# MLP layers reworked: PSUM banks and the ScalarE/VectorE shares alternate by batch tile, and layer 1 starts with the bottom features

A Trainium2 kernel in raw Bass, reviewed for correctness before it was run.

## The reference

~~~python
import numpy as np
import jax
import jax.numpy as jnp
def _softmax(x, axis=-1):
    return jax.nn.softmax(x, axis=axis)
def _gelu(x):
    return jax.nn.gelu(x, approximate=True)
def _silu(x):
    return jax.nn.silu(x)
def _sigmoid(x):
    return jax.nn.sigmoid(x)
def _layernorm(x, axis=-1, eps=1e-05):
    m = jnp.mean(x, axis=axis, keepdims=True)
    v = jnp.var(x, axis=axis, keepdims=True)
    return (x - m) / jnp.sqrt(v + eps)
def _scatter_add(tgt, idx, src, axis=0):
    return tgt.at[idx].add(src)
def _segment_sum(src, seg, n):
    return jax.ops.segment_sum(src, seg, n)
kernel_name = 'mk_dlrm_tower_d1_rec_r8_5defe3'
def setup_inputs(seed: int=0):
    np.random.seed(seed)
    _w = jnp.asarray
    def _rec_inputs():
        import jax
        import jax.numpy as jnp
        _tk = jax.random.key(seed)
        ids = jnp.stack([jax.random.randint(jax.random.fold_in(_tk, 200 + f), (512,), 0, v, jnp.int32) for f, v in enumerate([125000, 12500, 1000, 12500, 12500, 1000, 12500, 12500, 1250, 1000, 12500, 1000, 1250, 1000, 1250, 12500, 1250, 12500, 1000, 1250, 1000, 1250, 1000, 1000, 1250, 1250])], axis=1)
        tbl_0 = 0.05 * jax.random.normal(jax.random.fold_in(_tk, 500 + 0), (125000, 128), jnp.float32)
        tbl_1 = 0.05 * jax.random.normal(jax.random.fold_in(_tk, 500 + 1), (12500, 128), jnp.float32)
        tbl_2 = 0.05 * jax.random.normal(jax.random.fold_in(_tk, 500 + 2), (1000, 128), jnp.float32)
        tbl_3 = 0.05 * jax.random.normal(jax.random.fold_in(_tk, 500 + 3), (12500, 128), jnp.float32)
        tbl_4 = 0.05 * jax.random.normal(jax.random.fold_in(_tk, 500 + 4), (12500, 128), jnp.float32)
        tbl_5 = 0.05 * jax.random.normal(jax.random.fold_in(_tk, 500 + 5), (1000, 128), jnp.float32)
        tbl_6 = 0.05 * jax.random.normal(jax.random.fold_in(_tk, 500 + 6), (12500, 128), jnp.float32)
        tbl_7 = 0.05 * jax.random.normal(jax.random.fold_in(_tk, 500 + 7), (12500, 128), jnp.float32)
        tbl_8 = 0.05 * jax.random.normal(jax.random.fold_in(_tk, 500 + 8), (1250, 128), jnp.float32)
        tbl_9 = 0.05 * jax.random.normal(jax.random.fold_in(_tk, 500 + 9), (1000, 128), jnp.float32)
        tbl_10 = 0.05 * jax.random.normal(jax.random.fold_in(_tk, 500 + 10), (12500, 128), jnp.float32)
        tbl_11 = 0.05 * jax.random.normal(jax.random.fold_in(_tk, 500 + 11), (1000, 128), jnp.float32)
        tbl_12 = 0.05 * jax.random.normal(jax.random.fold_in(_tk, 500 + 12), (1250, 128), jnp.float32)
        tbl_13 = 0.05 * jax.random.normal(jax.random.fold_in(_tk, 500 + 13), (1000, 128), jnp.float32)
        tbl_14 = 0.05 * jax.random.normal(jax.random.fold_in(_tk, 500 + 14), (1250, 128), jnp.float32)
        tbl_15 = 0.05 * jax.random.normal(jax.random.fold_in(_tk, 500 + 15), (12500, 128), jnp.float32)
        tbl_16 = 0.05 * jax.random.normal(jax.random.fold_in(_tk, 500 + 16), (1250, 128), jnp.float32)
        tbl_17 = 0.05 * jax.random.normal(jax.random.fold_in(_tk, 500 + 17), (12500, 128), jnp.float32)
        tbl_18 = 0.05 * jax.random.normal(jax.random.fold_in(_tk, 500 + 18), (1000, 128), jnp.float32)
        tbl_19 = 0.05 * jax.random.normal(jax.random.fold_in(_tk, 500 + 19), (1250, 128), jnp.float32)
        tbl_20 = 0.05 * jax.random.normal(jax.random.fold_in(_tk, 500 + 20), (1000, 128), jnp.float32)
        tbl_21 = 0.05 * jax.random.normal(jax.random.fold_in(_tk, 500 + 21), (1250, 128), jnp.float32)
        tbl_22 = 0.05 * jax.random.normal(jax.random.fold_in(_tk, 500 + 22), (1000, 128), jnp.float32)
        tbl_23 = 0.05 * jax.random.normal(jax.random.fold_in(_tk, 500 + 23), (1000, 128), jnp.float32)
        tbl_24 = 0.05 * jax.random.normal(jax.random.fold_in(_tk, 500 + 24), (1250, 128), jnp.float32)
        tbl_25 = 0.05 * jax.random.normal(jax.random.fold_in(_tk, 500 + 25), (1250, 128), jnp.float32)
        _rk = jax.random.fold_in(_tk, 7)
        r_bottom_output = -0.000520686 + 1.00062 * jax.random.normal(jax.random.fold_in(_rk, 101), (512, 128), jnp.float32)
        W_top1 = 0.0456912 * jax.random.normal(jax.random.fold_in(_tk, 801), (479, 512), jnp.float32)
        W_top2 = 0.0441942 * jax.random.normal(jax.random.fold_in(_tk, 802), (512, 256), jnp.float32)
        W_top3 = 0.0625 * jax.random.normal(jax.random.fold_in(_tk, 803), (256, 1), jnp.float32)
        b_top1 = jnp.zeros((512,), jnp.float32)
        b_top2 = jnp.zeros((256,), jnp.float32)
        return (r_bottom_output, ids, tbl_0, tbl_1, tbl_2, tbl_3, tbl_4, tbl_5, tbl_6, tbl_7, tbl_8, tbl_9, tbl_10, tbl_11, tbl_12, tbl_13, tbl_14, tbl_15, tbl_16, tbl_17, tbl_18, tbl_19, tbl_20, tbl_21, tbl_22, tbl_23, tbl_24, tbl_25, W_top1, b_top1, W_top2, b_top2, W_top3)
    r_bottom_output, ids, tbl_0, tbl_1, tbl_2, tbl_3, tbl_4, tbl_5, tbl_6, tbl_7, tbl_8, tbl_9, tbl_10, tbl_11, tbl_12, tbl_13, tbl_14, tbl_15, tbl_16, tbl_17, tbl_18, tbl_19, tbl_20, tbl_21, tbl_22, tbl_23, tbl_24, tbl_25, W_top1, b_top1, W_top2, b_top2, W_top3 = _rec_inputs()
    def _L0_rec_setup():
        import jax, jax.numpy as jnp
        import numpy as np
        NUM_FEATURES = 27
        _TRIU_I, _TRIU_J = np.triu_indices(NUM_FEATURES, k=1)
        key = jax.random.key(seed)
        k1, k2 = jax.random.split(key)
        bottom_output = jax.random.normal(k1, (2048, 128), dtype=jnp.float32)
        embeddings = jax.random.normal(k2, (2048, 26, 128), dtype=jnp.float32)
        return {'bottom_output': bottom_output, 'embeddings': embeddings}
    _L0_rec_all = _L0_rec_setup()
    _L0_rec_in = {k: v for k, v in _L0_rec_all.items() if k in ()}
    del _L0_rec_all
    return {'r_bottom_output': r_bottom_output, 'ids': ids, 'tbl_0': tbl_0, 'tbl_1': tbl_1, 'tbl_2': tbl_2, 'tbl_3': tbl_3, 'tbl_4': tbl_4, 'tbl_5': tbl_5, 'tbl_6': tbl_6, 'tbl_7': tbl_7, 'tbl_8': tbl_8, 'tbl_9': tbl_9, 'tbl_10': tbl_10, 'tbl_11': tbl_11, 'tbl_12': tbl_12, 'tbl_13': tbl_13, 'tbl_14': tbl_14, 'tbl_15': tbl_15, 'tbl_16': tbl_16, 'tbl_17': tbl_17, 'tbl_18': tbl_18, 'tbl_19': tbl_19, 'tbl_20': tbl_20, 'tbl_21': tbl_21, 'tbl_22': tbl_22, 'tbl_23': tbl_23, 'tbl_24': tbl_24, 'tbl_25': tbl_25, 'W_top1': W_top1, 'b_top1': b_top1, 'W_top2': W_top2, 'b_top2': b_top2, 'W_top3': W_top3}
def reference(r_bottom_output, ids, tbl_0, tbl_1, tbl_2, tbl_3, tbl_4, tbl_5, tbl_6, tbl_7, tbl_8, tbl_9, tbl_10, tbl_11, tbl_12, tbl_13, tbl_14, tbl_15, tbl_16, tbl_17, tbl_18, tbl_19, tbl_20, tbl_21, tbl_22, tbl_23, tbl_24, tbl_25, W_top1, b_top1, W_top2, b_top2, W_top3):
    import jax
    import jax.numpy as jnp
    def _L0_rec_ref(bottom_output, embeddings):
        import jax, jax.numpy as jnp
        import numpy as np
        NUM_FEATURES = 27
        _TRIU_I, _TRIU_J = np.triu_indices(NUM_FEATURES, k=1)
        all_emb = jnp.concatenate([bottom_output[:, None, :], embeddings], axis=1)
        gram = jnp.einsum('bfd,bgd->bfg', all_emb, all_emb)
        return gram[:, _TRIU_I, _TRIU_J]
    e = jnp.stack([tbl_0[ids[:, 0]], tbl_1[ids[:, 1]], tbl_2[ids[:, 2]], tbl_3[ids[:, 3]], tbl_4[ids[:, 4]], tbl_5[ids[:, 5]], tbl_6[ids[:, 6]], tbl_7[ids[:, 7]], tbl_8[ids[:, 8]], tbl_9[ids[:, 9]], tbl_10[ids[:, 10]], tbl_11[ids[:, 11]], tbl_12[ids[:, 12]], tbl_13[ids[:, 13]], tbl_14[ids[:, 14]], tbl_15[ids[:, 15]], tbl_16[ids[:, 16]], tbl_17[ids[:, 17]], tbl_18[ids[:, 18]], tbl_19[ids[:, 19]], tbl_20[ids[:, 20]], tbl_21[ids[:, 21]], tbl_22[ids[:, 22]], tbl_23[ids[:, 23]], tbl_24[ids[:, 24]], tbl_25[ids[:, 25]]], axis=1)
    z = _L0_rec_ref(r_bottom_output, e)
    z = z.reshape(z.shape[0], -1)
    h = jnp.concatenate([z, r_bottom_output], axis=1)
    h = jnp.maximum(h @ W_top1 + b_top1, 0.0)
    h = jnp.maximum(h @ W_top2 + b_top2, 0.0)
    y = h @ W_top3
    return y
_drawn_inputs = setup_inputs
def setup_inputs(seed=0):
    import zlib
    import numpy as np
    out = dict(_drawn_inputs(seed))
    spreads = {'b_top1': (0.0, 0.1), 'b_top2': (0.0, 0.1)}
    factors = {}
    for name, (base, spread) in spreads.items():
        noise = np.random.default_rng([zlib.crc32(name.encode()), seed]).standard_normal(out[name].shape)
        drawn = base * np.exp(spread * noise) if base else spread * noise
        out[name] = jnp.asarray(drawn.astype(out[name].dtype))
    for name, factor in factors.items():
        out[name] = (out[name] * factor).astype(out[name].dtype)
    return out
~~~

## The kernel before

This version passed the check below.

~~~python
from contextlib import ExitStack
import concourse.bass as bass
from concourse import mybir
FP32 = mybir.dt.float32
FP32R = mybir.dt.float32r
INT32 = mybir.dt.int32
ALU = mybir.AluOpType
ACT = mybir.ActivationFunctionType
def feature_slots(small, first_half, F):
    always = [f for f in range(1, F) if f not in small]
    return [0] + always + small[first_half:] + small[:first_half]
def triangle(F, CH):
    rows = [F - 1 - CH * m for m in range(F // CH)]
    return rows, [sum(rows[:m]) for m in range(len(rows))]
def dlrm_program(nc, bottom_t, ids, ids_t, tables, small, first_half, w1_pairs, w1_bottom, b1, W2, b2, W3, y_out):
    P = 128
    D, B = bottom_t.shape
    TABLES = len(tables)
    F = TABLES + 1
    TILES = B // P
    FS = 32
    GS = P // FS
    GROUPS = P // GS
    H1, H2 = W2.shape
    N1, N2 = H1 // P, H2 // P
    NR = 8
    Q = tables[small[0] - 1].shape[0] // NR
    assert all(tables[f - 1].shape[0] == NR * Q for f in small)
    PLAIN = 1
    HB = B // 2
    TH = TILES // 2
    lookups = [(0, j) for j in range(first_half)]
    lookups += [(1, j) for j in (*range(PLAIN, len(small)), *range(PLAIN))]
    LK = len(lookups)
    half_done = [first_half - 1, LK - 1]
    def splits(q):
        return q >= PLAIN and lookups[q][1] not in [j for _, j in lookups[PLAIN:q]]
    def splits_by(q):
        return sum(splits(i) for i in range(q + 1))
    loads = [q for q in range(LK) if q < PLAIN or splits(q)]
    WB = 5
    def split_no(j):
        return next(splits_by(q) for q in range(PLAIN, LK) if lookups[q][1] == j)
    PB = first_half - PLAIN
    def parts(j):
        return (split_no(j) - 1) % PB
    def by_act(q):
        return 1 + q % 2 if splits(q) else 2
    def chunks_a(q):
        return sum(by_act(i) for i in range(q))
    def chunks_v(q):
        return NR * q - chunks_a(q)
    RA, RV = 6, 20
    RI = 5
    slots = feature_slots(small, first_half, F)
    slot_of = {f: s for s, f in enumerate(slots)}
    TU = 4
    def gathered(t):
        return slots[1:F - (first_half if t < TH else len(small))]
    def xunits(t):
        g = gathered(t)
        return [g[i:i + TU] for i in range(0, len(g), TU)]
    place = {f: k for k, f in enumerate(gathered(0))}
    GB = 4
    GU = 2 * GB
    NG = GROUPS // GU
    last = TILES - 1
    FR = 3
    CH = 3
    rows, first_row = triangle(F, CH)
    KZ = sum(rows)
    PACKS = len(rows)
    WEIGHTS = 6
    def xposes(t, u0=0, u1=F):
        return [("xpose", t, u) for u in range(u0, min(u1, len(xunits(t))))]
    def grams(t):
        return [("gram", NG * t + v) for v in range(NG)]
    def smalls(q0, q1):
        return [("small", q) for q in range(q0, q1)]
    def woven(steps, others, start=0):
        out = []
        others = list(others)
        for n, x in enumerate(steps[:-1]):
            out.append(x)
            if n >= start and others:
                out.append(others.pop(0))
        return out + others + steps[-1:]
    def named(text):
        kinds = {"s": "small", "g": "gram", "h": "high part", "l": "low part", "p": "one-hot", "a": "layer 1", "b": "layer 2", "c": "layer 3"}
        return [("xpose", int(w[1]), int(w[2])) if w[0] == "x" else (kinds[w[0]], int(w[1:])) for w in text.split()]
    plan = named("""p0 p1 h1 l1 h2 p2 l2 h3 s0 p3 l3 h4 s1 p4 l4 s2 x00 p5 s3 x01 h5 l5 p6 s4 x02 h6 l6 s5 x03 x04 s6
g0 p7 g1 x10 p8 g2 g3 x11 s7 p9 s8 p10 s9 x12 p11 s10 x13 a0 p12 s11 x14 b0 g4 x20 c0 h13 p13 l13 s12 g5 h14 p14 l14 g6 x21 g7 s13 x22 s14 x23 x24 x30
g8 g9 g10 g11 a1 x31 x32 b1 x33 x34 c1 g12 g13 g14 g15 a2 b2 c2 a3 b3 c3""")
    xsteps = [x for x in plan if x[0] in ("small", "xpose")]
    def copier(x):
        return "dve" if x[0] == "xpose" and x[1] and x[2] % 2 else "act"
    def copies_by(engine, x):
        return sum(copier(y) == engine for y in xsteps[:xsteps.index(x) + 1])
    def fills(x):
        return sum(y[0] != "small" for y in xsteps[:xsteps.index(x) + 1])
    ctx = ExitStack()
    with ctx:
        def sb(name, shape, dt=FP32):
            return ctx.enter_context(nc.sbuf_tensor(name, shape, dt))
        def pb(name, shape):
            return ctx.enter_context(nc.psum_tensor(name, shape, FP32))
        def sem(name):
            return ctx.enter_context(nc.semaphore(name))
        idx = sb("idx", [P, TILES, TABLES], INT32)
        ident = sb("ident", [P, P])
        row_int = sb("row_int", [P, NR], INT32)
        row = sb("row", [P, NR])
        minus_row = sb("minus_row", [P, NR])
        feat = sb("feat", [P, 2, len(gathered(0)), D])
        whole = sb("whole", [Q, WB, NR, D])
        hi = sb("hi", [Q, PB, NR, D], FP32R)
        lo = sb("lo", [Q, PB, NR, D], FP32R)
        ids_all = sb("ids_all", [Q, RI, HB], INT32)
        distance = sb("distance", [Q, HB])
        onehot_a = sb("onehot_a", [Q, RA, HB], FP32R)
        onehot_v = sb("onehot_v", [Q, RV, HB], FP32R)
        featT = sb("featT", [D, FR * P, FS])
        bottomT = sb("bottomT", [D, B])
        z = sb("z", [F, F, P])
        zT = sb("zT", [P, 2, CH, P])
        w1z = sb("w1z", [KZ, CH, H1])
        w1b = sb("w1b", [D, H1])
        w2 = sb("w2", [P, N1, H2])
        w3 = sb("w3", [P, N2])
        b1c = sb("b1c", [P, N1])
        b2c = sb("b2c", [P, N2])
        h1 = sb("h1", [P, N1, P])
        h2 = sb("h2", [P, N2, P])
        y = sb("y", [1, B])
        psX = [pb(f"psX{i}", [P, TU, P]) for i in range(2)]
        psG = [pb(f"psG{i}", [P, 2, 512]) for i in range(2)]
        psL = [pb(f"psL{i}", [P, 4, P]) for i in range(2)]
        idx_in = sem("idx_in")
        bottom_in = sem("bottom_in")
        rows_in = [[sem(f"rows_in_{t}_{u}") for u in range(len(xunits(t)))] for t in range(TILES)]
        whole_in = [sem(f"whole_in_{i}") for i in range(WB)]
        ids_in = [sem(f"ids_in_{i}") for i in range(RI)]
        weights_in = sem("weights_in")
        ident_zeroed = sem("ident_zeroed")
        ident_made = sem("ident_made")
        row_numbered = sem("row_numbered")
        row_made = sem("row_made")
        minus_row_made = sem("minus_row_made")
        pads_zeroed = sem("pads_zeroed")
        hi_made = sem("hi_made")
        lo_made = sem("lo_made")
        distance_made = sem("distance_made")
        onehot_a_made = sem("onehot_a_made")
        onehot_v_made = sem("onehot_v_made")
        onehot_a_used = sem("onehot_a_used")
        onehot_v_used = sem("onehot_v_used")
        xfilled = sem("xfilled")
        xcopied_a = sem("xcopied_a")
        xcopied_v = sem("xcopied_v")
        gram_done = sem("gram_done")
        zcopied_a = sem("zcopied_a")
        zcopied_v = sem("zcopied_v")
        packed = [sem(f"packed_{i}") for i in range(2)]
        packed_by_pool = sem("packed_by_pool")
        l1_done = sem("l1_done")
        h1_a = sem("h1_a")
        h1_v = sem("h1_v")
        l2_done = sem("l2_done")
        h2_a = sem("h2_a")
        h2_v = sem("h2_v")
        l3_done = sem("l3_done")
        y_made = sem("y_made")
        y_out_done = sem("y_out_done")
        xcopied = {"act": xcopied_a, "dve": xcopied_v}
        block = ctx.enter_context(nc.Block())
        def gram_block(n, s):
            v = psG[n % 2][FS * s:FS * s + F, :, 0:GB * GS * F]
            return v.rearrange("i k (g s j) -> i s j k g", g=GB, s=GS)[:, s]
        def z_block(n, s):
            b0 = GS * GU * (n % NG)
            v = z[:, :, b0:b0 + GS * GU].rearrange("i j (k g s) -> i s j k g", k=2, s=GS)
            return v[:, s]
        def tileT(t):
            b0 = P * ((t + 1) % FR)
            return featT[:, b0:b0 + P, :]
        def pack(eng, t, m, done):
            eng.dma_start(zT[first_row[m]:first_row[m] + rows[m], t % 2, :, :],
                          z[CH * m + 1:F, CH * m:CH * m + CH, :]).then_inc(done, 16)
        POOL_PACKS = 3
        @block.sync
        def _(sp):
            def load_ids(q):
                h, j = lookups[q]
                if q >= RI:
                    sp.wait_ge(onehot_a_made, chunks_a(q - RI + 1))
                    sp.wait_ge(onehot_v_made, chunks_v(q - RI + 1))
                sp.dma_start(ids_all[:, q % RI], ids_t[small[j] - 1:small[j], HB * h:HB * (h + 1)].to_broadcast([Q, HB])
                             ).then_inc(ids_in[q % RI], 16)
            def load_small(q):
                l = loads.index(q)
                if l >= WB:
                    before = loads[l - WB]
                    if before < PLAIN:
                        sp.wait_ge(onehot_a_used, chunks_a(before + 1))
                        sp.wait_ge(onehot_v_used, chunks_v(before + 1))
                    else:
                        sp.wait_ge(lo_made, splits_by(before))
                sp.dma_start(whole[:, l % WB], tables[small[lookups[q][1]] - 1].rearrange("(q r) d -> q r d", r=NR)
                             ).then_inc(whole_in[l % WB], 16)
            sp.dma_start(idx[:], ids.rearrange("(t p) f -> p t f", p=P)).then_inc(idx_in, 16)
            for q in range(WB):
                load_ids(q)
                load_small(q)
            sp.dma_start(bottomT[:], bottom_t).then_inc(bottom_in, 16)
            WEIGHT_LOADS = [
                (w1z[:], w1_pairs.rearrange("(c p) n -> p c n", c=CH)),
                (w1b[:], w1_bottom),
                (w2[:], W2.rearrange("(k p) n -> p k n", p=P)),
                (w3[:], W3.rearrange("(k p) o -> p (k o)", p=P)),
                (b1c[:], b1.rearrange("(k p) -> p k", p=P)),
                (b2c[:], b2.rearrange("(k p) -> p k", p=P)),
            ]
            WEIGHTS_AFTER = first_half
            def pack_tile(t):
                sp.wait_ge(zcopied_a, 2 * NG * (t + 1))
                sp.wait_ge(zcopied_v, 2 * NG * (t + 1))
                if t >= 2:
                    sp.wait_ge(l1_done, N1 * (t - 1))
                for m in range(POOL_PACKS if t == last else 0, PACKS):
                    pack(sp, t, m, packed[t % 2])
            for kind, *at in plan:
                if kind == "one-hot":
                    q, = at
                    if q + RI < LK:
                        load_ids(q + RI)
                    if q + 3 in loads[WB:]:
                        load_small(q + 3)
                    if q == WEIGHTS_AFTER:
                        with nc.allow_non_contiguous_dma(reason="a bias or a weight column over partitions"):
                            for dst, src in WEIGHT_LOADS:
                                sp.dma_start(dst, src).then_inc(weights_in, 16)
                elif kind == "gram" and at[0] % NG == NG - 1:
                    pack_tile(at[0] // NG)
            sp.wait_ge(y_made, TILES)
            sp.dma_start(y_out.rearrange("b o -> o b"), y[0:1, :]).then_inc(y_out_done, 16)
            sp.wait_ge(y_out_done, 16)
        @block.gpsimd
        def _(pool):
            nc.gpsimd.memset(ident[:], 0.0).then_inc(ident_zeroed, 1)
            nc.gpsimd.iota(row_int[:], pattern=[[1, NR]], base=0, channel_multiplier=NR).then_inc(row_numbered, 1)
            pool.wait_ge(ident_zeroed, 1)
            nc.gpsimd.affine_select(out=ident[:], in_=ident[:], compare_op=ALU.not_equal, fill=1.0, base=0,
                                    pattern=[[-1, P]], channel_multiplier=1).then_inc(ident_made, 1)
            pool.wait_ge(idx_in, 16)
            for t in range(TILES):
                for u, unit in enumerate(xunits(t)):
                    if t >= 2:
                        pool.wait_ge(xfilled, fills(("xpose", t - 2, u)))
                    for f in unit:
                        nc.gpsimd.indirect_dma_start(
                            feat[:, t % 2, place[f], :], None, tables[f - 1],
                            bass.IndirectOffsetOnAxis(idx[:, t, f - 1:f], 0)).then_inc(rows_in[t][u], 16)
            pool.wait_ge(zcopied_a, 2 * NG * TILES)
            pool.wait_ge(zcopied_v, 2 * NG * TILES)
            pool.wait_ge(l1_done, N1 * (last - 1))
            for m in range(POOL_PACKS):
                pack(pool, last, m, packed_by_pool)
        @block.tensor
        def _(pe):
            def x_free(n):
                if n >= 2:
                    before = xsteps[n - 2]
                    pe.wait_ge(xcopied[copier(before)], copies_by(copier(before), before))
            def look_up(n, q):
                x_free(n)
                h, j = lookups[q]
                out = psX[n % 2][:, 0:TH, :].rearrange("d t b -> d (t b)")
                if q < PLAIN:
                    pe.wait_ge(whole_in[q % WB], 16)
                else:
                    pe.wait_ge(hi_made, split_no(j))
                    pe.wait_ge(lo_made, split_no(j))
                ca = by_act(q)
                for r in range(NR):
                    if r < ca:
                        k = chunks_a(q) + r
                        onehot, made, used = onehot_a[:, k % RA, :], onehot_a_made, onehot_a_used
                    else:
                        k = chunks_v(q) + r - ca
                        onehot, made, used = onehot_v[:, k % RV, :], onehot_v_made, onehot_v_used
                    pe.wait_ge(made, k + 1)
                    if q < PLAIN:
                        done = nc.tensor.matmul(out, whole[:, q % WB, r, :], onehot.bitcast(FP32),
                                                start=(r == 0), stop=(r == NR - 1))
                    else:
                        nc.tensor.matmul(out, hi[:, parts(j), r, :], onehot, start=(r == 0), stop=False)
                        done = nc.tensor.matmul(out, lo[:, parts(j), r, :], onehot, start=False, stop=(r == NR - 1))
                    done.then_inc(used, 1)
            def transpose(n, t, u):
                x_free(n)
                pe.wait_ge(rows_in[t][u], 16 * len(xunits(t)[u]))
                for k, f in enumerate(xunits(t)[u]):
                    done = nc.tensor.transpose(psX[n % 2][:, k, :], feat[:, t % 2, place[f], :], ident[:])
                done.then_inc(xfilled, 1)
            def gram(n):
                t, v = n // NG, n % NG
                if v == 0:
                    newest = ("xpose", t, len(xunits(t)) - 1)
                    pe.wait_ge(xcopied_a, max(copies_by("act", newest),
                                              copies_by("act", ("small", half_done[t // TH]))))
                    if copies_by("dve", newest):
                        pe.wait_ge(xcopied_v, copies_by("dve", newest))
                if n == 0:
                    pe.wait_ge(pads_zeroed, 1)
                if n >= 2:
                    pe.wait_ge(zcopied_a, 2 * (n - 1))
                    pe.wait_ge(zcopied_v, 2 * (n - 1))
                for g in range(GU):
                    b = GS * (GU * v + g)
                    four = tileT(t)[:, b:b + GS, :]
                    done = nc.tensor.matmul(psG[n % 2][:, g // GB, (g % GB) * GS * F:(g % GB + 1) * GS * F],
                                            four.rearrange("d s f -> d (s f)"), four[:, :, 0:F],
                                            start=True, stop=True)
                done.then_inc(gram_done, 1)
            def layer_1(t):
                if t == 0:
                    pe.wait_ge(weights_in, 16 * WEIGHTS)
                if t >= 1:
                    pe.wait_ge(h2_v, t)
                    pe.wait_ge(y_made, t)
                mine = POOL_PACKS if t == last else 0
                pe.wait_ge(packed[t % 2], 16 * (PACKS * (t // 2 + 1) - mine))
                if mine:
                    pe.wait_ge(packed_by_pool, 16 * mine)
                h1_read = (h1_a, h1_v)
                for o in range(N1):
                    if o >= 2:
                        pe.wait_ge(h1_read[o % 2], 2 * t + o // 2)
                    out = psL[o % 2][:, o // 2, :]
                    for c in range(CH):
                        nc.tensor.matmul(out, w1z[:, c, P * o:P * (o + 1)], zT[0:KZ, t % 2, c, :],
                                         start=(c == 0), stop=False)
                    nc.tensor.matmul(out, w1b[:, P * o:P * (o + 1)], bottomT[:, P * t:P * (t + 1)],
                                     start=False, stop=True).then_inc(l1_done, 1)
            def layer_2(t):
                pe.wait_ge(h1_a, 2 * (t + 1))
                for o in range(N2):
                    for c in range(N1):
                        if (o, c) == (0, N1 - 1):
                            pe.wait_ge(h1_v, 2 * (t + 1))
                        elif (o, c) == (0, 1):
                            pe.wait_ge(h1_v, 2 * t + 1)
                        done = nc.tensor.matmul(psL[o][:, 2, :], w2[:, c, P * o:P * (o + 1)],
                                                h1[:, c, :], start=(c == 0), stop=(c == N1 - 1))
                    done.then_inc(l2_done, 1)
            def layer_3(t):
                for c, ready in enumerate((h2_a, h2_v)):
                    pe.wait_ge(ready, t + 1)
                    done = nc.tensor.matmul(psL[0][0:1, 3, :], w3[:, c:c + 1], h2[:, c, :],
                                            start=(c == 0), stop=(c == N2 - 1))
                done.then_inc(l3_done, 1)
            pe.wait_ge(ident_made, 1)
            for kind, *at in plan:
                if kind == "small":
                    look_up(xsteps.index((kind, *at)), *at)
                elif kind == "xpose":
                    transpose(xsteps.index((kind, *at)), *at)
                elif kind == "gram":
                    gram(*at)
                elif kind == "layer 1":
                    layer_1(*at)
                elif kind == "layer 2":
                    layer_2(*at)
                elif kind == "layer 3":
                    layer_3(*at)
        def copy_rows(eng_copy, t, u):
            k, s0 = len(xunits(t)[u]), slot_of[xunits(t)[u][0]]
            n = xsteps.index(("xpose", t, u))
            return eng_copy(tileT(t)[:, :, s0:s0 + k],
                            psX[n % 2][:, 0:k, :].rearrange("d f b -> d b f"))
        @block.scalar
        def _(act):
            def split_high(q):
                l, j = loads.index(q), lookups[q][1]
                act.wait_ge(whole_in[l % WB], 16 * (l // WB + 1))
                if split_no(j) > PB:
                    former = lookups[[i for i in loads if splits(i)][split_no(j) - 1 - PB]][1]
                    act.wait_ge(onehot_v_used, chunks_v(max(i for i in range(LK) if lookups[i][1] == former) + 1))
                nc.scalar.activation(hi[:, parts(j)], whole[:, l % WB], ACT.Copy).then_inc(hi_made, 1)
            def make_onehot(q):
                act.wait_ge(ids_in[q % RI], 16 * (q // RI + 1))
                for r in range(by_act(q)):
                    k = chunks_a(q) + r
                    if k:
                        act.wait_ge(onehot_a_made, k)
                    nc.scalar.activation(distance[:], ids_all[:, q % RI], ACT.Abs,
                                         bias=minus_row[0:Q, r:r + 1]).then_inc(distance_made, 1)
                    act.wait_ge(distance_made, k + 1)
                    if k >= RA:
                        act.wait_ge(onehot_a_used, k - RA + 1)
                    nc.scalar.activation(onehot_a[:, k % RA, :], distance[:], ACT.Relu, bias=1.0,
                                         scale=-1.0).then_inc(onehot_a_made, 1)
            def copy_looked_up(q):
                h, j = lookups[q]
                n = xsteps.index(("small", q))
                act.wait_ge(onehot_v_used, chunks_v(q + 1))
                t = TH * h
                if q == first_half:
                    act.wait_ge(gram_done, NG * (t + TH - FR))
                b0 = P * ((t + 1) % FR)
                nc.scalar.activation(featT[:, b0:b0 + HB, slot_of[small[j]]],
                                     psX[n % 2][:, 0:TH, :].rearrange("d t b -> d (t b)"),
                                     ACT.Copy).then_inc(xcopied_a, 1)
            def copy_transposed(t, u):
                n = xsteps.index(("xpose", t, u))
                act.wait_ge(xfilled, fills(("xpose", t, u)))
                if u == 0:
                    act.wait_ge(bottom_in, 16)
                    nc.scalar.activation(tileT(t)[:, :, slot_of[0]], bottomT[:, P * t:P * (t + 1)], ACT.Copy)
                copy_rows(lambda out, in_: nc.scalar.activation(out, in_, ACT.Copy), t, u).then_inc(xcopied_a, 1)
            def copy_gram(n):
                t = n // NG
                if t and n % NG == 0:
                    act.wait_ge(packed[(t - 1) % 2], 16 * PACKS * ((t + 1) // 2))
                act.wait_ge(gram_done, n + 1)
                for s in (0, 1):
                    nc.scalar.activation(z_block(n, s), gram_block(n, s), ACT.Copy).then_inc(zcopied_a, 1)
            def layer_1(t):
                if t == 0:
                    act.wait_ge(weights_in, 16 * WEIGHTS)
                for o in (0, 2):
                    act.wait_ge(l1_done, N1 * t + o + 1)
                    nc.scalar.activation(h1[:, o, :], psL[0][:, o // 2, :], ACT.Relu,
                                         bias=b1c[:, o:o + 1]).then_inc(h1_a, 1)
            def layer_2(t):
                act.wait_ge(l2_done, N2 * t + 1)
                nc.scalar.activation(h2[:, 0, :], psL[0][:, 2, :], ACT.Relu, bias=b2c[:, 0:1]).then_inc(h2_a, 1)
            def layer_3(t):
                act.wait_ge(l3_done, t + 1)
                nc.scalar.activation(y[0:1, P * t:P * (t + 1)], psL[0][0:1, 3, :], ACT.Copy).then_inc(y_made, 1)
            act.wait_ge(row_numbered, 1)
            nc.scalar.activation(minus_row[:], row_int[:], ACT.Copy, scale=-1.0).then_inc(minus_row_made, 1)
            act.wait_ge(minus_row_made, 1)
            for kind, *at in plan:
                if kind == "high part":
                    split_high(*at)
                elif kind == "one-hot":
                    make_onehot(*at)
                elif kind == "small":
                    copy_looked_up(*at)
                elif kind == "xpose":
                    if copier((kind, *at)) == "act":
                        copy_transposed(*at)
                elif kind == "gram":
                    copy_gram(*at)
                elif kind == "layer 1":
                    layer_1(*at)
                elif kind == "layer 2":
                    layer_2(*at)
                elif kind == "layer 3":
                    layer_3(*at)
        @block.vector
        def _(dve):
            def split_low(q):
                j = lookups[q][1]
                dve.wait_ge(hi_made, splits_by(q))
                nc.vector.tensor_tensor(lo[:, parts(j)], whole[:, loads.index(q) % WB], hi[:, parts(j)], ALU.subtract
                                        ).then_inc(lo_made, 1)
            def make_onehot(q):
                dve.wait_ge(ids_in[q % RI], 16 * (q // RI + 1))
                for r in range(by_act(q), NR):
                    k = chunks_v(q) + r - by_act(q)
                    if k >= RV:
                        dve.wait_ge(onehot_v_used, k - RV + 1)
                    nc.vector.tensor_scalar(onehot_v[:, k % RV, :], ids_all[:, q % RI], row[0:Q, r:r + 1],
                                            None, ALU.is_equal).then_inc(onehot_v_made, 1)
            def copy_transposed(t, u):
                dve.wait_ge(xfilled, fills(("xpose", t, u)))
                copy_rows(nc.vector.tensor_copy, t, u).then_inc(xcopied_v, 1)
            def copy_gram(n):
                t = n // NG
                if t and n % NG == 0:
                    dve.wait_ge(packed[(t - 1) % 2], 16 * PACKS * ((t + 1) // 2))
                dve.wait_ge(gram_done, n + 1)
                for s in (2, 3):
                    nc.vector.tensor_copy(z_block(n, s), gram_block(n, s)).then_inc(zcopied_v, 1)
            def layer_1(t):
                if t == 0:
                    dve.wait_ge(weights_in, 16 * WEIGHTS)
                for o in (1, 3):
                    dve.wait_ge(l1_done, N1 * t + o + 1)
                    nc.vector.tensor_scalar(h1[:, o, :], psL[1][:, o // 2, :], b1c[:, o:o + 1], 0.0,
                                            ALU.add, ALU.max).then_inc(h1_v, 1)
            def layer_2(t):
                dve.wait_ge(l2_done, N2 * t + 2)
                nc.vector.tensor_scalar(h2[:, 1, :], psL[1][:, 2, :], b2c[:, 1:2], 0.0,
                                        ALU.add, ALU.max).then_inc(h2_v, 1)
            dve.wait_ge(row_numbered, 1)
            nc.vector.tensor_copy(row[:], row_int[:]).then_inc(row_made, 1)
            dve.wait_ge(row_made, 1)
            nc.vector.memset(featT[:, :, F:FS], 0.0).then_inc(pads_zeroed, 1)
            for kind, *at in plan:
                if kind == "low part":
                    split_low(*at)
                elif kind == "one-hot":
                    make_onehot(*at)
                elif kind == "xpose":
                    if copier((kind, *at)) == "dve":
                        copy_transposed(*at)
                elif kind == "gram":
                    copy_gram(*at)
                elif kind == "layer 1":
                    layer_1(*at)
                elif kind == "layer 2":
                    layer_2(*at)
def kernel(**inputs):
    import numpy as _np
    import concourse.bacc as _bacc
    from concourse import mybir as _mybir
    from concourse.bass_utils import run_bass_kernel_spmd as _run
    nc = _bacc.Bacc("TRN2", target_bir_lowering=False, num_devices=1)
    F = 1 + inputs["ids"].shape[1]
    table_names = [f"tbl_{i}" for i in range(F - 1)]
    small = [f for f in range(1, F) if inputs[table_names[f - 1]].shape[0] == 1000][:8]
    first_half = 7
    W1 = _np.asarray(inputs["W_top1"])
    slots, CH = feature_slots(small, first_half, F), 3
    rows, first_row = triangle(F, CH)
    w1_pairs = _np.zeros((CH, sum(rows), W1.shape[1]), W1.dtype)
    for i in range(F):
        for j in range(i + 1, F):
            f, g = sorted((slots[i], slots[j]))
            pair = f * (F - 1) - f * (f - 1) // 2 + g - f - 1
            w1_pairs[i % CH, first_row[i // CH] + j - (CH * (i // CH) + 1)] = W1[pair]
    laid_out = {
        "bottom_t": _np.asarray(inputs["r_bottom_output"]).T,
        "ids": inputs["ids"],
        "ids_t": _np.asarray(inputs["ids"]).T,
        "w1_pairs": w1_pairs.reshape(-1, W1.shape[1]),
        "w1_bottom": W1[F * (F - 1) // 2:],
        "b1": inputs["b_top1"], "W2": inputs["W_top2"], "b2": inputs["b_top2"], "W3": inputs["W_top3"],
        **{name: inputs[name] for name in table_names},
    }
    arrays, args = {}, {}
    for name, value in laid_out.items():
        a = _np.ascontiguousarray(value)
        arrays[f"in_{name}"] = a
        args[name] = nc.dram_tensor(f"in_{name}", a.shape, _mybir.dt.from_np(a.dtype), kind="ExternalInput").ap()
    y = nc.dram_tensor("out_y", (inputs["ids"].shape[0], 1), _mybir.dt.float32, kind="ExternalOutput").ap()
    dlrm_program(nc, args["bottom_t"], args["ids"], args["ids_t"], [args[n] for n in table_names], small, first_half,
                 args["w1_pairs"], args["w1_bottom"], args["b1"], args["W2"], args["b2"], args["W3"], y)
    r = _run(nc, [arrays], core_ids=[0])
    return r.results[0]["out_y"]
~~~

## The change

The change lets the TensorE start layer 1 of a batch tile before the packed pair products have arrived and before the previous tile's output row has been read. It puts the `w1b` × `bottomT` product first in each accumulation group and moves the wait for `packed` behind the first such product. It also swaps the roles of the two `psL` banks on odd tiles, so that a tile's first output falls in the bank the previous tile's layer 3 did not use. ScalarE keeps reading `psL[0]` and VectorE `psL[1]`, so the column blocks of `h1` and `h2` and the copy into `y` change engine with the tile's parity.

~~~diff
--- before.py
+++ after.py
@@ -324,40 +324,44 @@
                 done.then_inc(gram_done, 1)
             def layer_1(t):
                 if t == 0:
                     pe.wait_ge(weights_in, 16 * WEIGHTS)
-                if t >= 1:
-                    pe.wait_ge(h2_v, t)
-                    pe.wait_ge(y_made, t)
-                mine = POOL_PACKS if t == last else 0
-                pe.wait_ge(packed[t % 2], 16 * (PACKS * (t // 2 + 1) - mine))
-                if mine:
-                    pe.wait_ge(packed_by_pool, 16 * mine)
                 h1_read = (h1_a, h1_v)
                 for o in range(N1):
+                    bank = (o + t) % 2
+                    if o == 1 and t >= 1:
+                        pe.wait_ge(y_made, t)
                     if o >= 2:
-                        pe.wait_ge(h1_read[o % 2], 2 * t + o // 2)
-                    out = psL[o % 2][:, o // 2, :]
+                        pe.wait_ge(h1_read[bank], 2 * t + o // 2)
+                    out = psL[bank][:, o // 2, :]
+                    nc.tensor.matmul(out, w1b[:, P * o:P * (o + 1)], bottomT[:, P * t:P * (t + 1)],
+                                     start=True, stop=False)
+                    if o == 0:
+                        mine = POOL_PACKS if t == last else 0
+                        pe.wait_ge(packed[t % 2], 16 * (PACKS * (t // 2 + 1) - mine))
+                        if mine:
+                            pe.wait_ge(packed_by_pool, 16 * mine)
                     for c in range(CH):
-                        nc.tensor.matmul(out, w1z[:, c, P * o:P * (o + 1)], zT[0:KZ, t % 2, c, :],
-                                         start=(c == 0), stop=False)
-                    nc.tensor.matmul(out, w1b[:, P * o:P * (o + 1)], bottomT[:, P * t:P * (t + 1)],
-                                     start=False, stop=True).then_inc(l1_done, 1)
+                        done = nc.tensor.matmul(out, w1z[:, c, P * o:P * (o + 1)], zT[0:KZ, t % 2, c, :],
+                                                start=False, stop=(c == CH - 1))
+                    done.then_inc(l1_done, 1)
             def layer_2(t):
-                pe.wait_ge(h1_a, 2 * (t + 1))
+                first, second = (h1_a, h1_v) if t % 2 == 0 else (h1_v, h1_a)
+                pe.wait_ge(first, 2 * (t + 1))
                 for o in range(N2):
                     for c in range(N1):
-                        if (o, c) == (0, N1 - 1):
-                            pe.wait_ge(h1_v, 2 * (t + 1))
-                        elif (o, c) == (0, 1):
-                            pe.wait_ge(h1_v, 2 * t + 1)
-                        done = nc.tensor.matmul(psL[o][:, 2, :], w2[:, c, P * o:P * (o + 1)],
+                        if (o, c) == (0, 1):
+                            pe.wait_ge(second, 2 * t + 1)
+                        elif (o, c) == (0, N1 - 1):
+                            pe.wait_ge(second, 2 * (t + 1))
+                        done = nc.tensor.matmul(psL[(o + t) % 2][:, 2, :], w2[:, c, P * o:P * (o + 1)],
                                                 h1[:, c, :], start=(c == 0), stop=(c == N1 - 1))
                     done.then_inc(l2_done, 1)
             def layer_3(t):
-                for c, ready in enumerate((h2_a, h2_v)):
-                    pe.wait_ge(ready, t + 1)
-                    done = nc.tensor.matmul(psL[0][0:1, 3, :], w3[:, c:c + 1], h2[:, c, :],
+                h2_made = (h2_a, h2_v)
+                for c in range(N2):
+                    pe.wait_ge(h2_made[(c + t) % 2], t + 1)
+                    done = nc.tensor.matmul(psL[t % 2][0:1, 3, :], w3[:, c:c + 1], h2[:, c, :],
                                             start=(c == 0), stop=(c == N2 - 1))
                 done.then_inc(l3_done, 1)
             pe.wait_ge(ident_made, 1)
             for kind, *at in plan:
@@ -427,18 +431,20 @@
                     nc.scalar.activation(z_block(n, s), gram_block(n, s), ACT.Copy).then_inc(zcopied_a, 1)
             def layer_1(t):
                 if t == 0:
                     act.wait_ge(weights_in, 16 * WEIGHTS)
-                for o in (0, 2):
+                for o in range(t % 2, N1, 2):
                     act.wait_ge(l1_done, N1 * t + o + 1)
                     nc.scalar.activation(h1[:, o, :], psL[0][:, o // 2, :], ACT.Relu,
                                          bias=b1c[:, o:o + 1]).then_inc(h1_a, 1)
             def layer_2(t):
-                act.wait_ge(l2_done, N2 * t + 1)
-                nc.scalar.activation(h2[:, 0, :], psL[0][:, 2, :], ACT.Relu, bias=b2c[:, 0:1]).then_inc(h2_a, 1)
+                o = t % 2
+                act.wait_ge(l2_done, N2 * t + o + 1)
+                nc.scalar.activation(h2[:, o, :], psL[0][:, 2, :], ACT.Relu, bias=b2c[:, o:o + 1]).then_inc(h2_a, 1)
             def layer_3(t):
-                act.wait_ge(l3_done, t + 1)
-                nc.scalar.activation(y[0:1, P * t:P * (t + 1)], psL[0][0:1, 3, :], ACT.Copy).then_inc(y_made, 1)
+                if t % 2 == 0:
+                    act.wait_ge(l3_done, t + 1)
+                    nc.scalar.activation(y[0:1, P * t:P * (t + 1)], psL[0][0:1, 3, :], ACT.Copy).then_inc(y_made, 1)
             act.wait_ge(row_numbered, 1)
             nc.scalar.activation(minus_row[:], row_int[:], ACT.Copy, scale=-1.0).then_inc(minus_row_made, 1)
             act.wait_ge(minus_row_made, 1)
             for kind, *at in plan:
@@ -486,16 +492,21 @@
                     nc.vector.tensor_copy(z_block(n, s), gram_block(n, s)).then_inc(zcopied_v, 1)
             def layer_1(t):
                 if t == 0:
                     dve.wait_ge(weights_in, 16 * WEIGHTS)
-                for o in (1, 3):
+                for o in range(1 - t % 2, N1, 2):
                     dve.wait_ge(l1_done, N1 * t + o + 1)
                     nc.vector.tensor_scalar(h1[:, o, :], psL[1][:, o // 2, :], b1c[:, o:o + 1], 0.0,
                                             ALU.add, ALU.max).then_inc(h1_v, 1)
             def layer_2(t):
-                dve.wait_ge(l2_done, N2 * t + 2)
-                nc.vector.tensor_scalar(h2[:, 1, :], psL[1][:, 2, :], b2c[:, 1:2], 0.0,
+                o = 1 - t % 2
+                dve.wait_ge(l2_done, N2 * t + o + 1)
+                nc.vector.tensor_scalar(h2[:, o, :], psL[1][:, 2, :], b2c[:, o:o + 1], 0.0,
                                         ALU.add, ALU.max).then_inc(h2_v, 1)
+            def layer_3(t):
+                if t % 2:
+                    dve.wait_ge(l3_done, t + 1)
+                    nc.vector.tensor_copy(y[0:1, P * t:P * (t + 1)], psL[1][0:1, 3, :]).then_inc(y_made, 1)
             dve.wait_ge(row_numbered, 1)
             nc.vector.tensor_copy(row[:], row_int[:]).then_inc(row_made, 1)
             dve.wait_ge(row_made, 1)
             nc.vector.memset(featT[:, :, F:FS], 0.0).then_inc(pads_zeroed, 1)
@@ -512,8 +523,10 @@
                 elif kind == "layer 1":
                     layer_1(*at)
                 elif kind == "layer 2":
                     layer_2(*at)
+                elif kind == "layer 3":
+                    layer_3(*at)
 def kernel(**inputs):
     import numpy as _np
     import concourse.bacc as _bacc
     from concourse import mybir as _mybir
~~~

## The check

The check is the build for the chip, then a run in the instruction-level simulator with its race detector on. The run must end, and the outputs must be finite and agree with the reference within bounds. The ways it can end:

A. it passes
B. a data race: two accesses to the same memory (SBUF, PSUM or DRAM) that nothing orders, a PSUM bank conflict among them
C. a semaphore race: a wait that different increments can meet, or an increment or clear that is not ordered with a wait and can change what the wait sees
D. deadlock or hang: instructions wait on each other for ever, whether the build finds the cycle, the simulator stops, or the run times out
E. NaN or inf turns up in an output or on the way
F. wrong values: finite, but they differ from the reference by more than the check allows
G. a read of memory that was never written or still holds another tile's data, or an access out of bounds
H. the build refuses the kernel: no space, an operand or instruction that the hardware rules do not allow, or a check of the builder such as low-precision accumulation
I. the chip stops the program with an error

## The review, before the run

**Bank ownership.** Layer 1 writes `psL[(o + t) % 2]`. ScalarE takes `range(t % 2, N1, 2)`, which is exactly the set with `(o + t) % 2 == 0`; VectorE takes `range(1 - t % 2, N1, 2)`, the rest. In layer 2, ScalarE's `o = t % 2` is in bank 0 and VectorE's `o = 1 - t % 2` in bank 1. Layer 3 uses `psL[t % 2]`, read by ScalarE on even tiles and VectorE on odd ones. No engine reads the wrong bank.

**First write of a tile, without the old waits.** This is the riskiest edit. At `o == 0` the PE writes bank t%2 with no wait on `h2_v` or `y_made`.
- The last reader of that bank in tile t-1 is the layer 2 read of `o = 1`.
- `layer_3(t-1)` at c=1 waits on `h2_made[(1 + t - 1) % 2]`, which is `h2_made[t % 2]`, to reach t. That is this bank's reader.
- The row for `y` lies in bank (t-1)%2, first touched again at `o == 1`, after `pe.wait_ge(y_made, t)`. Safe.

**Slots within layer 1.** For t=1 the banks run 1, 0, 1, 0. At o=2 the PE waits `h1_v >= 3`; VectorE's o=0 step raises it to 3 after `l1_done >= 5`. At o=3 it waits `h1_a >= 3`, raised by ScalarE's o=1 step. Each `start=True` clears written-bits across the bank, but the other slots hold finished groups that have already been read.

**Layer 2.** On odd tiles `first` is `h1_v`. `h1_v >= 2(t+1)` covers `h1[:, 0]`, `h1[:, 2]` and VectorE's reads of bank 1, where o=0 writes. `h1_a >= 2t+1` and then `2t+2` cover `h1[:, 1]` and `h1[:, 3]`; the second also frees bank 0 before o=1. Even tiles are as before.

**Layer 3.** `h2[:, c]` comes from ScalarE when c equals t%2, and `h2_made[(c + t) % 2]` names that semaphore. The c=0 wait also shows that the destination bank's slot 2 has been read.

**`h1` and `h2` writers change engine.** At t=1 VectorE overwrites the `h1[:, 0]` that ScalarE wrote at t=0. It waits for `l1_done >= 5`, raised by PE after `layer_2(0)`, which had waited on ScalarE and read the block. The same chain orders `h2` through `l2_done`.

**Earlier reads of `bottomT` and `w1b`.** The PE has no direct wait on `bottom_in`. `gram(0)`, before `a0` in the plan, waits on `xcopied_a` past x00, and ScalarE waits `bottom_in` before that copy. `w1b` is covered by `weights_in >= 96`.

**`zT`.** Every pair-product matmul follows the `packed` waits at `o == 0`. `l1_done` now rides on the last `w1z` matmul, so the waits of `pack_tile` and GpSimd on 4(t-1) still cover all reads of the old `zT` half.

**`y_made`, two producers.** This place deserves the least trust: ScalarE increments for tiles 0 and 2, VectorE for 1 and 3. Each increment waits on `l3_done >= t+1`, and the PE issues that tile's layer 3 only after `y_made >= t`. So the increments are a chain, and no later one can meet an earlier wait. SP's wait for 4 follows all four writes of `y`.

**Deadlock.** VectorE now waits at c1 on `l3_done >= 2`. The PE reaches c1 needing `h2_a`, `h2_v` and earlier transpose copies, all before c1 in their own streams. Around a1, x31 needs x24's copy, x32 x30's, x33 VectorE's x31 and x34 ScalarE's x32; all precede c1. SP's order is unchanged.

**Numerics and build.** Only the fp32 summation order changes. Group flags are one start and one stop. Shapes are unchanged, and `psX`, `psG` and `psL` still take 2+4+2 banks. VectorE's copy of `psL[1][0:1, 3, :]` is an ordinary PSUM read.

Chances: A 92%, B 3%, C 2%, D 1%, E 0.3%, F 0.7%, G 0.3%, H 0.5%, I 0.2%.

Forecast: A

## The result

The version passed the check.

## An earlier try

An earlier version of this change read memory that it had not written, or went out of bounds:

~~~text
RuntimeError: Attempt to read data for sbuf tensor minus_row (id: 10) accessed memory that's uninitialized
~~~

From that version to this one:

~~~diff
--- before.py
+++ after.py
@@ -444,6 +444,9 @@
                 if t % 2 == 0:
                     act.wait_ge(l3_done, t + 1)
                     nc.scalar.activation(y[0:1, P * t:P * (t + 1)], psL[0][0:1, 3, :], ACT.Copy).then_inc(y_made, 1)
+            act.wait_ge(row_numbered, 1)
+            nc.scalar.activation(minus_row[:], row_int[:], ACT.Copy, scale=-1.0).then_inc(minus_row_made, 1)
+            act.wait_ge(minus_row_made, 1)
             for kind, *at in plan:
                 if kind == "high part":
                     split_high(*at)
~~~

## Which parts matter

Each of these was run through the same check:

- the change without its part at lines 328 to 353 (from `if t >= 1:`) of the kernel before: failed with a data race ("PsumBankConflict: PSUM bank conflict (core 0): DVE READ(psL1) and the earlier PE WRITE(psL1) both use PSUM bank 7, partitions 0-31, and nothing orders them: the earlier instruction is PE instruction #419 and engine DVE is only synchronized with PE instructions through #418. Two engines may not access one 2048-byte PSUM bank within the same 32-partition quadrant at the same time, reads included and whether or not their bytes overlap (here partitions 0-127 on PE and 0-127 on DVE): the bank is one single-ported RAM per partition and the hardware does not ar")
- the change without its part at lines 495 to 516 (from `dve.wait_ge(l2_done, N2 * t + 2)`) of the kernel before: failed with a data race ("RaceCondition: Single-core race (core 0) / WRITE(h2) without proper synchronization with prior op WRITE(h2) which is DVE instruction #139, but this WRITE is only synchronized with DVE instructions through #137. / Prior Instruction I-1791 : DVE TensorScalarPtr wait:S[l2_done]>=4 out=[dt.float32@h2_set+128:[[256, 128], [1, 128]]] in=[dt.float32@psL1_set+256:[[512, 128], [1, 128]], dt.float32@b2c_set+1:[[2, 128], [1, 1]], 0] op0=AluOpType.add reverse0=False op1=AluOpType.max reverse1=False apply_transpose=False is_tensor_scalar_addr=False is_scalar_tensor_t")

## Why

The three layers agree on one rule: step `o` of tile `t` lives in bank `(o + t) % 2`, ScalarE reads `psL[0]` and VectorE reads `psL[1]`. PE's waits on `h1_a`, `h1_v`, `h2_a` and `h2_v` and the readers' waits on `l2_done` were rewritten to follow that rule.

**PE and readers change together.** PE writes `out = psL[bank][:, o // 2, :]`. ScalarE takes `for o in range(t % 2, N1, 2)`, which is the set with `(o + t) % 2 == 0`, and VectorE takes the rest.

The run without the PE part at lines 328 to 353 shows what breaks otherwise. At t=1 VectorE waits for `l1_done` of 4·1 + 0 + 1 = 5 and reads `psL[1]`. The old PE code puts step 0 in `psL[0]` and goes on to write step 1 into `psL[1]`. Nothing orders that write and the read. The tool reported "DVE READ(psL1) and the earlier PE WRITE(psL1) both use PSUM bank 7". The message names no trip, but t=1 is the first at which the two rules differ.

**Layer 2 shares and `h2` blocks.** At t=1 ScalarE now writes `h2[:, 1]` and VectorE `h2[:, 0]`. The run without the VectorE part at lines 495 to 516 kept VectorE on `h2[:, 1]` for every tile. Its reported instruction waits `l2_done` >= 4, which is 2·1 + 2, so it belongs to t=1. ScalarE waits for the same value and writes the same block, so neither is ordered after the other. The tool reported a race on `WRITE(h2)`. The printed text does not name the engine of the later write, but the code leaves only ScalarE. That part also held VectorE's `layer_3`. Without it `y_made` would stop at 1, and `pe.wait_ge(y_made, t)` in `layer_1(2)` could not be met. The race was reported first.

**The first write of a tile, with its old waits gone.** Step 0 of tile t opens a group in bank t%2 with no wait on `h2_v` or `y_made` ahead of it in `layer_1`. The last read of that bank is layer 2's step 1 of tile t-1, since (1 + t - 1) % 2 = t % 2. `pe.wait_ge(h2_made[(c + t) % 2], t + 1)` in `layer_3(t-1)` at c=1 waits for exactly that reader, to count t. The row for `y` lies in the other bank, first written at `o == 1`, behind `if o == 1 and t >= 1:` and its wait. Moving that wait to `o == 2` would let PE write a bank still being read (not run).

**Order inside the group.** The `w1b` matmul has `start=True, stop=False`, and the `w1z` matmuls follow with `start=False`. The wait on `packed` stands before the first `w1z` matmul, so `zT` is not read early. `done.then_inc(l1_done, 1)` sits on the last `w1z` matmul. Left on the `w1b` matmul, it would release readers to an unfinished sum (not run).

**`y_made` has two producers.** ScalarE adds for tiles 0 and 2, VectorE for 1 and 3. PE starts layer 3 of a tile only after `y_made` has reached t, so the increments form a chain.

**The earlier try.** It lacked the three ScalarE lines that fill `minus_row`. `make_onehot` reads `bias=minus_row[0:Q, r:r + 1]`, so the simulator stopped on memory that was uninitialized. That fault lay outside the bank scheme.

**Not settled.** No run left out a single wait, the ScalarE part, PE's layer 3 or VectorE's layer 1, so the need for each rests on the code.

## On a chip

The pass does not show that the earlier start of layer 1 saves any time on a chip; no timing is shown. The Trainium skill's page "PSUM — Partial Sum Buffer" says that two engines on one bank and quadrant at once raise an error on the chip without stalling, so the bank order checked here matters there too, but no chip run is shown.

## The review in hindsight

The forecast of A was right. The deciding step was the one on the removed waits: "`layer_3(t-1)` at c=1 waits on `h2_made[(1 + t - 1) % 2]`, which is `h2_made[t % 2]`, to reach t. That is this bank's reader." It found the replacement for the old `h2_v` wait instead of assuming one.

The first paragraph, which matched the sets of `o` on ScalarE and VectorE to PE's bank, covers what the run without the PE part broke. The paragraph on `h1` and `h2` writers names the `l2_done` chain from tile to tile. It does not spell out that within one odd tile the two engines must write different `h2` blocks; that follows from the bank paragraph's `o = t % 2` and `o = 1 - t % 2`. The run without the VectorE part failed on exactly that.

The review named `y_made` as the place deserving least trust and closed it with the chain through `l3_done`. No run shown tests that place alone.

## What to carry to other kernels

When banks or engine shares start to alternate with the trip, write out the rule once and check the writer, each reader and each output block against it for the first odd trip; the runs with one side left on the old rule failed with a PSUM bank conflict and a double write. When a wait is removed from the top of a step, look for another wait, still ahead of the write in the writer's own stream, that covers the last reader of the same bank, and check its count. After editing one engine's block, confirm that its setup lines are still there: the earlier try lost the lines that fill `minus_row`.
